# A change to a kernel

A Trainium2 kernel in Tile. Each change is traced through the code before it is run; then its result is given, and at the end why.

## The reference

~~~python
import numpy as np
import jax
import jax.numpy as jnp
def _softmax(x, axis=-1):
    return jax.nn.softmax(x, axis=axis)
def _gelu(x):
    return jax.nn.gelu(x, approximate=True)
def _silu(x):
    return jax.nn.silu(x)
def _sigmoid(x):
    return jax.nn.sigmoid(x)
def _layernorm(x, axis=-1, eps=1e-05):
    m = jnp.mean(x, axis=axis, keepdims=True)
    v = jnp.var(x, axis=axis, keepdims=True)
    return (x - m) / jnp.sqrt(v + eps)
def _scatter_add(tgt, idx, src, axis=0):
    return tgt.at[idx].add(src)
def _segment_sum(src, seg, n):
    return jax.ops.segment_sum(src, seg, n)
kernel_name = 'mk_adaln_d1_jaxref_r8_563a82'
def setup_inputs(seed: int=0):
    np.random.seed(seed)
    _w = jnp.asarray
    def _L0_attn_setup():
        import jax, jax.numpy as jnp
        import numpy as np
        D_HEAD = 64
        MASK_FILL = -1000000.0
        key = jax.random.key(seed)
        ks = jax.random.split(key, 5)
        batch, seq, d_model, n_heads, d_head = (4, 256, 128, 16, D_HEAD)
        bound_qkv = float(np.sqrt(6.0 / (d_model + n_heads * d_head)))
        bound_out = float(np.sqrt(6.0 / (d_head + n_heads * d_model)))
        return {'resid': jax.random.normal(ks[0], (batch, seq, d_model), dtype=jnp.float32), 'W_Q': jax.random.uniform(ks[1], (d_model, n_heads, d_head), jnp.float32, -bound_qkv, bound_qkv), 'W_K': jax.random.uniform(ks[2], (d_model, n_heads, d_head), jnp.float32, -bound_qkv, bound_qkv), 'W_V': jax.random.uniform(ks[3], (d_model, n_heads, d_head), jnp.float32, -bound_qkv, bound_qkv), 'W_out': jax.random.uniform(ks[4], (d_head, n_heads, d_model), jnp.float32, -bound_out, bound_out), 'b_out': jnp.zeros((d_model,), dtype=jnp.float32)}
    _L0_attn_in = _L0_attn_setup()
    def _L0_ffn_setup():
        import jax, jax.numpy as jnp
        import numpy as np
        from jax import lax
        D = 128
        H = 512
        E = 8
        TOPK = 2
        key = jax.random.key(seed)
        ks = jax.random.split(key, 7)
        s = 0.02
        return {'x': jax.random.normal(ks[0], (2, 256, D), dtype=jnp.float32), 'W1': jax.random.normal(ks[1], (E, D, H), dtype=jnp.float32) * s, 'b1': jnp.zeros((E, H), dtype=jnp.float32), 'W2': jax.random.normal(ks[2], (E, H, D), dtype=jnp.float32) * s, 'b2': jnp.zeros((E, D), dtype=jnp.float32), 'Wr': jax.random.normal(ks[3], (D, E), dtype=jnp.float32) * s, 'br': jnp.zeros((E,), dtype=jnp.float32)}
    _L0_ffn_in = _L0_ffn_setup()
    _L0_c = _w((lambda *s: np.random.randn(*s).astype(np.float32) * 0.05)(16, 128))
    _L0_wmod = _w((lambda *s: np.random.randn(*s).astype(np.float32) * 0.05)(128, 6 * 128) * 128 ** (-0.5))
    _d = {'L0_attn_resid': _L0_attn_in['resid'], 'L0_attn_W_Q': _L0_attn_in['W_Q'], 'L0_attn_W_K': _L0_attn_in['W_K'], 'L0_attn_W_V': _L0_attn_in['W_V'], 'L0_attn_W_out': _L0_attn_in['W_out'], 'L0_attn_b_out': _L0_attn_in['b_out'], 'L0_ffn_W1': _L0_ffn_in['W1'], 'L0_ffn_b1': _L0_ffn_in['b1'], 'L0_ffn_W2': _L0_ffn_in['W2'], 'L0_ffn_b2': _L0_ffn_in['b2'], 'L0_ffn_Wr': _L0_ffn_in['Wr'], 'L0_ffn_br': _L0_ffn_in['br'], 'L0_c': _L0_c, 'L0_wmod': _L0_wmod}
    _x0 = _d['L0_attn_resid']
    _d['L0_attn_resid'] = jax.random.normal(jax.random.fold_in(jax.random.key(seed), 1), (16, 512, 128), dtype=_x0.dtype)
    del _x0
    return _d
def reference(L0_attn_resid, L0_attn_W_Q, L0_attn_W_K, L0_attn_W_V, L0_attn_W_out, L0_attn_b_out, L0_ffn_W1, L0_ffn_b1, L0_ffn_W2, L0_ffn_b2, L0_ffn_Wr, L0_ffn_br, L0_c, L0_wmod):
    def _L0_attn_ref(resid, W_Q, W_K, W_V, W_out, b_out):
        import jax, jax.numpy as jnp
        import numpy as np
        D_HEAD = 64
        MASK_FILL = -1000000.0
        seq = resid.shape[1]
        d_head = W_Q.shape[-1]
        q = jnp.einsum('bsd,dhk->bshk', resid, W_Q)
        k = jnp.einsum('bsd,dhk->bshk', resid, W_K)
        v = jnp.einsum('bsd,dhk->bshk', resid, W_V)
        scores = jnp.einsum('bqhk,bkhd->bhqd', q, k.astype(q.dtype)) if False else jnp.einsum('bqhc,bshc->bhqs', q, k)
        scores = scores / jnp.sqrt(jnp.asarray(d_head, dtype=scores.dtype))
        causal_mask = jnp.triu(jnp.ones((seq, seq), dtype=bool), k=1)
        scores = jnp.where(causal_mask, MASK_FILL, scores)
        probs = jax.nn.softmax(scores, axis=-1)
        z = jnp.einsum('bhqs,bshc->bqhc', probs, v)
        out = jnp.einsum('bqhc,chd->bqd', z, W_out) + b_out
        return out
    def _L0_ffn_ref(x, W1, b1, W2, b2, Wr, br):
        import jax, jax.numpy as jnp
        import numpy as np
        from jax import lax
        D = 128
        H = 512
        E = 8
        TOPK = 2
        B, S, _ = x.shape
        xf = x.reshape(-1, D)
        logits = xf @ Wr + br
        topv, _ = lax.top_k(logits, TOPK)
        thresh = topv[:, TOPK - 1:TOPK]
        masked = jnp.where(logits >= thresh, logits, -jnp.inf)
        weights = jax.nn.softmax(masked, axis=-1)
        h = jax.nn.gelu(jnp.einsum('td,edh->eth', xf, W1) + b1[:, None, :], approximate=False)
        expert_out = jnp.einsum('eth,ehd->etd', h, W2) + b2[:, None, :]
        out = jnp.einsum('etd,te->td', expert_out, weights)
        return out.reshape(B, S, D)
    x = L0_attn_resid
    mod = (_silu(L0_c) @ L0_wmod).reshape(L0_c.shape[0], 6, 1, -1)
    sa, ca, ga, sb, cb, gb = (mod[:, 0], mod[:, 1], mod[:, 2], mod[:, 3], mod[:, 4], mod[:, 5])
    ga = (2 * (ga >= 0) - 1) * jnp.maximum(jnp.abs(ga), 0.25)
    gb = (2 * (gb >= 0) - 1) * jnp.maximum(jnp.abs(gb), 0.25)
    h = _layernorm(x, axis=-1) * (1 + ca) + sa
    x = x + ga * _L0_attn_ref(h, L0_attn_W_Q, L0_attn_W_K, L0_attn_W_V, L0_attn_W_out, L0_attn_b_out)
    h = _layernorm(x, axis=-1) * (1 + cb) + sb
    x = x + gb * _L0_ffn_ref(h, L0_ffn_W1, L0_ffn_b1, L0_ffn_W2, L0_ffn_b2, L0_ffn_Wr, L0_ffn_br)
    return x
_drawn_inputs = setup_inputs
def setup_inputs(seed=0):
    import zlib
    import numpy as np
    out = dict(_drawn_inputs(seed))
    spreads = {'L0_attn_b_out': (0.0, 0.338),
     'L0_ffn_b1': (0.0, 0.8),
     'L0_ffn_b2': (0.0, 0.487),
     'L0_ffn_br': (0.0, 0.46)}
    factors = {'L0_attn_W_Q': 8.0,
     'L0_attn_W_K': 8.0,
     'L0_attn_W_V': 4.134,
     'L0_attn_W_out': 4.081,
     'L0_ffn_W1': 5.97,
     'L0_ffn_W2': 5.39,
     'L0_ffn_Wr': 3.655}
    for name, (base, spread) in spreads.items():
        noise = np.random.default_rng([zlib.crc32(name.encode()), seed]).standard_normal(out[name].shape)
        drawn = base * np.exp(spread * noise) if base else spread * noise
        out[name] = jnp.asarray(drawn.astype(out[name].dtype))
    for name, factor in factors.items():
        out[name] = (out[name] * factor).astype(out[name].dtype)
    return out
~~~

## The kernel

This version passes the check below. Parts that the changes do not touch are left out, as marked.

~~~python
from contextlib import ExitStack
import concourse.bass as bass
import concourse.tile as tile
from concourse import mybir
from concourse._compat import with_exitstack
from concourse.bass import ts
from concourse.masks import make_causal_mask, make_identity
FP = mybir.dt.float32
I32 = mybir.dt.int32
AF = mybir.ActivationFunctionType
ALU = mybir.AluOpType
AX = mybir.AxisListType
P = 128
# ... lines 14 to 16 left out
def kernel_body(
# ... lines 18 to 33 left out
    out: bass.AP,
):
    nc = tc.nc
    B, S, D = resid.shape
    NH, DH = w_q.shape[1:]
    E, _, HID = w1.shape
    assert D == P and 2 * DH == P and S == 512 and NH == 16 and E == 8
    NT = S // P
    NP = NH // 2
    VH = 2 if NH * DH > 512 else 1
# ... lines 44 to 56 stand in the diff
    work = ctx.enter_context(tc.tile_pool(name="work", bufs=2))
    small = ctx.enter_context(tc.tile_pool(name="small", bufs=3))
    ring = ctx.enter_context(tc.tile_pool(name="ring", bufs=4, space=bass.MemoryType.PSUM))
    def banks(name):
        return ring.tile([P, 2, 512], FP, tag="ring", name=name)
    def bank(name):
        return banks(name)[:, 0, :]
    rt = ctx.enter_context(tc.tile_pool(name="rt", bufs=1))
    dram = ctx.enter_context(tc.tile_pool(name="dram", bufs=1, space=bass.MemoryType.DRAM))
# ... lines 66 to 68 left out
    class Pinned:
        last, free = None, []
        def behind(self, ins, others):
            for other in others:
                tc.add_manual_dep(
# ... lines 74 to 76 left out
                    reason="program order",
                )
        def call(self, name, free, *args, **kw):
            made = getattr(nc.gpsimd, name)(*args, **kw)
            self.behind(made.ins, [self.last] if self.last else [])
            if free:
                self.free.append(made.ins)
            else:
                self.behind(made.ins, self.free)
                self.last, self.free = made.ins, []
            return made
# ... lines 88 to 98 left out
    wmod_sb = work.tile([P, 6, D], FP, tag="pT", name="wmod_sb")
# ... lines 100 to 127 left out
    nc.scalar.activation(sg, c_sb, AF.Exp, scale=-1.0)
# ... lines 129 to 131 left out
    ps = bank("ps_scT")
# ... lines 133 to 135 left out
    ps = bank("ps_mod")
# ... lines 137 to 141 left out
    ps = bank("ps_gate")
# ... lines 143 to 156 left out
    ps = bank("ps_ss")
# ... lines 158 to 163 left out
        ps = bank(f"ps_{name}_{b}")
# ... lines 165 to 171 left out
    def gate_a(b):
        copy = gate_rows(b, 0, "ga")
        evictions.append(lambda: gates.update({b: copy()}))
    ps = bank("ps_b1")
    nc.tensor.transpose(ps[:, : E * NHC], b1_sb, ident[: E * NHC, : E * NHC])
# ... lines 177 to 186 stand in the diff
        for k in range(NHC):
            nc.sync.dma_start(
                out=wall[:, HID + k * D : HID + (k + 1) * D].rearrange("(e p) d -> e p d", p=P),
                in_=w2[:, k * P : (k + 1) * P, :],
            )
        nc.sync.dma_start(
            out=wall[:, HID + NHC * D : HID + NHC * D + D].rearrange("(e p) d -> e p d", p=P),
            in_=b2.unsqueeze(1).to_broadcast([E, P, D]),
        )
        nc.sync.dma_start(
            out=wall[:, ROWW - NHC :].rearrange("(e p) k -> p e k", p=P),
            in_=b1T.rearrange("p (e k) -> p e k", k=NHC),
# ... lines 199 to 206 stand in the diff
    nc.gpsimd.affine_select(
        out=after, in_=after, pattern=[[-1, P]], base=0, channel_multiplier=1,
        compare_op=ALU.is_ge, fill=1.0,
# ... lines 210 to 225 stand in the diff
        x = x_tiles[b]
        n = f"{b}_{which}"
        st = small.tile([P, NT, nc.vector.BN_STATS_DIM], FP, tag="st", name=f"st_{n}", bufs=2)
        mv = small.tile([P, NT, nc.vector.BN_AGGR_DIM], FP, tag="mv", name=f"mv_{n}", bufs=2)
        for t in range(NT):
            nc.vector.bn_stats(out=st[:, t, :], in_=x[:, t, :])
            nc.vector.bn_aggr(out=mv[:, t, :], in_=st[:, t, :])
        rstd = small.tile([P, NT], FP, tag="rstd", name=f"rstd_{n}", bufs=2)
        nc.vector.tensor_scalar_add(rstd, mv[:, :, 1], EPS)
        xn = work.tile([P, NT, D], FP, tag="xn", name=f"xn_{n}")
        xn_tiles[b, which] = (xn, mv, rstd)
    def deviation(b, which):
        _, _, rstd = xn_tiles[b, which]
# ... lines 239 to 245 left out
    def transposed(b, hT):
        xn, _, _ = xn_tiles.pop((b, 0))
        ps = bank(f"ps_hT_{b}")
# ... lines 249 to 254 left out
    def modulation_rows(b):
        ps = bank(f"ps_row_{b}")
        nc.tensor.matmul(ps[:, : 2 * D], ident[:, b : b + 1].to_broadcast([P, P]), shift_scale, start=True, stop=True)
        row = small.tile([P, 2 * D], FP, tag="row", name=f"row_{b}", bufs=2)
# ... lines 259 to 261 left out
    h2_rows = {b: dram.tile([S, D], FP, name=f"h2_rows_{b}") for b in range(B)}
# ... lines 263 to 265 left out
    def kept(a):
        return a.rearrange("(p t) d -> p t d", p=P)
    offs = {}
    def offset(b):
        _, mv, rstd = xn_tiles[b, 1]
        offs[b] = small.tile([P, NT], FP, tag="off", name=f"off_{b}", bufs=2)
        nc.vector.scalar_tensor_tensor(offs[b], mv[:, :, 0], -1.0, rstd, ALU.mult, ALU.mult)
    def second_norm(b):
        x = x_tiles[b]
        xn, _, rstd = xn_tiles.pop((b, 1))
        row = row_tiles.pop(b)
        off = offs.pop(b)
# ... lines 278 to 281 left out
        full = [P, NT, D]
# ... lines 283 to 287 left out
    hT1 = {}
# ... lines 289 to 294 left out
        ps = banks(f"ps_qk_{b}_{n}")
        nc.tensor.matmul(ps[:, 0, :], wq_sb[:, ts(n, P)], hT1[b], start=True, stop=True)
        nc.tensor.matmul(ps[:, 1, :], wk_sb[:, ts(n, P)], hT1[b], start=True, stop=True)
        qk = work.tile([P, 2, S], FP, tag="qk", name=f"qk_{b}_{n}")
# ... lines 299 to 304 left out
        ps = banks(f"ps_v_{b}_{vh}_{half_of}")
# ... lines 306 to 313 left out
        qk = qk_tiles[b, n]
        ps = banks(f"sc_{b}_{n}_{tiles[0]}")
        width = sum((i + 1) * P for i in tiles)
        p = work.tile([P, 2, width], FP, tag=f"p_{tiles[0]}", name=f"p_{b}_{n}_{tiles[0]}")
        off = 0
# ... lines 319 to 329 left out
        ps, p, r = p_tiles[b, n, i]
# ... lines 331 to 346 left out
        _, p, r = p_tiles[b, n, i]
        nmax, den, _ = stats[b, n, i]
# ... lines 349 to 353 left out
        _, p, r = p_tiles[b, n, i]
        _, den, rden = stats.pop((b, n, i))
# ... lines 356 to 360 left out
            pT_tiles[b, n] = work.tile([P, 2, NT, S], FP, tag="pT", name=f"pT_{b}_{n}")
        pT = pT_tiles[b, n]
        ps = banks(f"ps_pT_{b}_{n}_{tiles[0]}")
        copies = []
        off = 0
# ... lines 366 to 383 left out
        v, pT = v_tiles[b, n // (NP // VH)], pT_tiles.pop((b, n))
        col = n % (NP // VH) * P
        ps = bank(f"ps_z_{b}_{n}")
# ... lines 387 to 398 left out
    def attend(cur, prev, nxt, first=(), middle=(), last=()):
# ... lines 400 to 438 left out
        ps = bank(f"ps_o_{b}_{half_of}")
# ... lines 440 to 452 left out
        ps = attn_out.pop((b, half_of))
# ... lines 454 to 460 left out
    def attended(b):
        x = x_tiles[b]
        ga = gates.pop(b)
        o = attn_sum.pop(b)
        gpsimd.tensor_tensor(o, o, ga.unsqueeze(1).to_broadcast([P, NT, D]), ALU.mult)
        gpsimd.tensor_tensor(x, x, o, ALU.add)
    logit_banks = {}
    def logits(b):
        ps = bank(f"ps_r_{b}")
# ... lines 470 to 494 stand in the diff
        for t in range(NT):
            nc.vector.max(top[:, t, :], lg[:, t, :])
        nc.vector.tensor_tensor(wt, lg, top[:, :, 0:1].to_broadcast(full), ALU.subtract)
        nc.scalar.activation(wt, wt, AF.Exp)
        nc.vector.tensor_tensor(sel, lg, top[:, :, 1:2].to_broadcast(full), ALU.is_ge)
        nc.vector.tensor_mul(wt, wt, sel)
        nc.vector.tensor_reduce(den, wt, AX.X, ALU.add)
        nc.vector.reciprocal(den, den)
        nc.vector.tensor_tensor(wt, wt, den.unsqueeze(2).to_broadcast(full), ALU.mult)
    def first_hT(b):
        hT1[b] = work.tile([P, S], FP, tag="hT1", name=f"hT1_{b}")
# ... lines 506 to 508 left out
        ps = bank(f"ps_hT2_{b}")
# ... lines 510 to 521 left out
    def finishing(b):
        return [
# ... lines 524 to 529 left out
            lambda: layernorm(b, 1),
            lambda: deviation(b, 1),
            lambda: offset(b),
            lambda: second_norm(b),
            lambda: second_hT(b),
# ... lines 535 to 672 stand in the diff
    def weight_block(k):
        blocks[k] = work.tile([P, 3, ROWW], FP, tag="pT", name=f"wexp_{k}")
        for j in range(3):
            if 3 * k + j < len(TILES):
                g, s = TILES[3 * k + j]
                row = nc.values_load(
                    groups[g].rows_of[0:1, s : s + 1],
                    engines=(ET.SP,),
                    min_val=0,
                    max_val=(E - 1) * P,
                    skip_runtime_bounds_check_because="the expert's number is clamped",
                )
                nc.sync.dma_start(out=blocks[k][:, j, :], in_=wall[bass.ds(row, P), :])
    def slot_weights(k):
# ... lines 687 to 716 stand in the diff
            nc.scalar.activation(
                hid[:, j, :], parts[j], AF.Gelu, bias=wts[:, ROWW - NHC + j : ROWW - NHC + j + 1]
            )
        return hid
# ... lines 721 to 729 stand in the diff
                    hid[:, j, ts(c, P)],
                    wts[:, HID + j * D : HID + (j + 1) * D],
                    start=(j == 0),
# ... lines 733 to 748 stand in the diff
                out=ys[g],
                out_offset=bass.IndirectOffsetOnAxis(ap=to_rows[k][:, c : c + 1], axis=0),
                in_=y_blocks[k // YB][:, k % YB, c, :],
                in_offset=None,
# ... lines 753 to 760 stand in the diff
        hid = {}
        for k in range(n + 1):
            if k % 2 == 0 and k + 6 < n:
                slot_load(k + 6)
            if k < n:
                hid[k] = slot_hidden(k, hT.pop(k))
            if k + 1 < n:
                hT[k + 1] = slot_rows(k + 1)
            if k > 1:
                slot_send(k - 2)
            if k > 0:
                slot_out(k - 1, hid.pop(k - 1))
            if k % 3 == 0 and 0 < k and k + 3 < n:
                weight_block(k // 3 + 1)
# ... lines 775 to 804 stand in the diff
        e = 3 * len(dense_blocks)
        m = min(3, E - e)
        if m <= 0:
            return
        wts = work.tile([P, 3, ROWW], FP, tag="pT", name=f"dense_w_{e}_{len(blocks)}")
        for j in range(m):
            nc.sync.dma_start(out=wts[:, j, :], in_=wall[(e + j) * P : (e + j + 1) * P, :])
        dense_blocks.append(wts)
    def dense_hidden(e, wts, hT):
        halves = []
        for k in range(0, NHC, 2):
            hid = work.tile([P, 2, S], FP, tag=("qk", "p_3")[k // 2], name=f"dense_hid_{e}_{k}")
# ... lines 817 to 820 left out
            for j in range(2):
                at = ROWW - NHC + k + j
# ... lines 823 to 825 left out
        ps = bank(f"ps_de_{e}")
# ... lines 827 to 847 left out
    def dense(b, hT, x, wt):
        gb = gate_rows(b, 1, "gb")()
        y = work.tile([P, NT, D], FP, tag="o", name=f"dense_y_{b}", bufs=1)
        nc.vector.memset(y, 0.0)
        hid = {}
        while len(dense_blocks) < 2:
            dense_block()
        for e in range(E + 1):
            if e < E:
                hid[e] = dense_hidden(e, dense_blocks[e // 3][:, e % 3, :], hT)
            if e > 0:
                dense_out(e - 1, dense_blocks[(e - 1) // 3][:, (e - 1) % 3, :], hid.pop(e - 1), wt, y)
            if e and e % 3 == 0:
                dense_block()
            yield
        dense_blocks.clear()
        nc.vector.tensor_tensor(y, y, gb.unsqueeze(1).to_broadcast([P, NT, D]), ALU.mult)
        nc.vector.tensor_tensor(y, y, x, ALU.add)
        nc.sync.dma_start(out=in_rows(out[b]), in_=y)
    def dense_rest(b):
        h = work.tile([P, NT, D], FP, tag="hT1", name=f"rest_h_{b}")
        nc.sync.dma_start(out=h, in_=kept(h2_rows[b]))
        x = work.tile([P, NT, D], FP, tag="x", name=f"rest_x_{b}", bufs=3)
        nc.sync.dma_start(out=x, in_=in_rows(out[b]))
        hT = work.tile([P, S], FP, tag="hT2", name=f"rest_hT_{b}", bufs=1)
        ps = bank(f"ps_rest_{b}")
# ... lines 874 to 883 stand in the diff
                return
    for part in starting(0):
# ... lines 886 to 892 stand in the diff
        nxt = pairs[at + 1] if at + 1 < len(pairs) else None
        first, middle, last = [], [], []
        if n == 0 and b + 1 < B and b + 1 not in x_tiles:
            load_x(b + 1)
        if (b, n) == (0, 2):
            lay_out()
        if b + 1 < B:
            ln, dev, norm, hT, v0, v1 = starting(b + 1)
            middle += {2: [ln]}.get(n, [])
            last += {2: [dev], 4: [norm]}.get(n, [])
            first += {5: [hT], 6: [v0], 7: [v1]}.get(n, [])
        if n in (0, 4):
            first.append(lambda b=b, n=n: project_v(b, 1, n // 4))
        if b:
            ga, o0, o1, add0, add1, row, ln, dev, off, norm, hT, lg, wt = finishing(b - 1)
# ... lines 908 to 970 stand in the diff
    some = const.tile([P, 1], I32, name="some")
    nc.vector.tensor_copy(some, ps[:, 0:1])
    with tc.If(nc.values_load(some[0:1, 0:1], min_val=0, max_val=P) > 0):
        for b in range(B):
            dense_rest(b)
# ... lines 976 to 991 left out
_OUTS = [((16, 512, 128), "float32")]
def kernel(**inputs):
# ... lines 994 to 1000 left out
    for name in _INS:
        a = _np.ascontiguousarray(inputs[name])
        arrays[f"in_{name}_dram"] = a
        args.append(nc.dram_tensor(f"in_{name}_dram", a.shape, _mybir.dt.from_np(a.dtype), kind="ExternalInput").ap())
    for i, (shape, dtype) in enumerate(_OUTS):
        dt = _mybir.dt.from_np(_np.dtype(dtype))
        args.append(nc.dram_tensor(f"out_{i}_dram", shape, dt, kind="ExternalOutput").ap())
# ... lines 1008 to 1010 left out
    got = tuple(r.results[0][f"out_{i}_dram"] for i in range(len(_OUTS)))
    return got[0]
~~~

## The check

Each version is built for the chip and then run in the instruction-level simulator with its race detector on. The run must end, and the outputs must be finite and agree with the reference within bounds. A version can fail by a data race, a semaphore race, a deadlock, NaN or inf, wrong values, a read of memory that it has not written, or a refusal by the build. The simulator fills memory that was never written with NaN and refuses most reads of bytes that still belong to an earlier tile. Tile gives a tile its slot at its first write; tiles of one tag take their slots in the order in which the code first writes them, while other ready work may be reordered; a deadlock over slots is found when the kernel is built.

## Change 1, to the kernel above

~~~diff
--- before.py
+++ after.py
@@ -44,13 +44,15 @@
     VW = NH * DH // VH
     NHC = HID // P
     LAST = B - 1
-    GROUPS = [list(range(0, 11)), list(range(11, B))]
+    GROUPS = [list(range(0, B - 2)), [B - 2, B - 1]]
     GROUP_OF = {b: g for g, members in enumerate(GROUPS) for b in members}
-    TT = 256
-    C = TT // P
+    TT = [256, 128]
+    C = [n // P for n in TT]
     NO_ROW = 1 << 24
-    GT = [len(members) * NT for members in GROUPS]
-    NST = [2 * n * P // TT + E - 1 for n in GT]
+    def tiles_after(g, elements):
+        return 2 * elements * S // TT[g] + E - 1
+    NST = [tiles_after(g, len(members)) for g, members in enumerate(GROUPS)]
+    FRESH = [S // n for n in TT]
     ROWW = HID + NHC * D + D + NHC
     QSCALE = 1.0 / float(DH) ** 0.5
     const = ctx.enter_context(tc.tile_pool(name="const", bufs=1))
@@ -177,10 +179,10 @@
     b1T = const.tile([P, E * NHC], FP, name="b1T")
     nc.vector.tensor_copy(b1T, ps[:, : E * NHC])
     wall = dram.tile([E * P, ROWW], FP, name="wall")
-    empty = const.tile([P, C, D + 1], FP, name="empty")
+    empty = const.tile([P, max(C), D + 1], FP, name="empty")
     nc.gpsimd.memset(empty, 0.0)
     nc.gpsimd.memset(empty.bitcast(I32)[:, :, D : D + 1], NO_ROW)
-    hs = [dram.tile([NST[g] * TT, D + 1], FP, name=f"hs_{g}") for g in range(len(GROUPS))]
+    hs = [dram.tile([NST[g] * TT[g], D + 1], FP, name=f"hs_{g}") for g in range(len(GROUPS))]
     ys = [dram.tile([2 * len(members) * S, D], FP, name=f"ys_{g}") for g, members in enumerate(GROUPS)]
     def lay_out():
         nc.sync.dma_start(out=wall[:, :HID], in_=w1.rearrange("e d h -> (e d) h"))
@@ -199,8 +201,11 @@
         )
         for g in range(len(GROUPS)):
             nc.sync.dma_start(
-                out=hs[g].rearrange("(s p c) d -> p s (c d)", p=P, c=C),
-                in_=empty.rearrange("p c d -> p (c d)").unsqueeze(1).to_broadcast([P, NST[g], C * (D + 1)]),
+                out=hs[g].rearrange("(s p c) d -> p s (c d)", p=P, c=C[g]),
+                in_=empty[:, : C[g], :]
+                .rearrange("p c d -> p (c d)")
+                .unsqueeze(1)
+                .to_broadcast([P, NST[g], C[g] * (D + 1)]),
             )
     after = const.tile([P, P], FP, name="after")
     nc.gpsimd.memset(after, 0.0)
@@ -210,16 +215,16 @@
     )
     ones = const.tile([P, P], FP, name="ones")
     nc.gpsimd.memset(ones, 1.0)
-    full_tiles = [n * P // TT for n in GT]
-    tile_rows = const.tile([P, max(full_tiles)], FP, name="tile_rows")
-    nc.gpsimd.iota(tile_rows, pattern=[[TT, max(full_tiles)]], base=0, channel_multiplier=0,
-                   allow_small_or_imprecise_dtypes=True)
-    slot_no = const.tile([P, max(NST)], FP, name="slot_no")
-    nc.gpsimd.iota(slot_no, pattern=[[1, max(NST)]], base=0, channel_multiplier=0,
-                   allow_small_or_imprecise_dtypes=True)
-    part_no = const.tile([P, 1], FP, name="part_no")
-    nc.gpsimd.iota(part_no, pattern=[[0, 1]], base=0, channel_multiplier=1,
-                   allow_small_or_imprecise_dtypes=True)
+    tile_rows = [const.tile([P, NST[g]], FP, name=f"tile_rows_{g}") for g in range(len(GROUPS))]
+    for g in range(len(GROUPS)):
+        nc.gpsimd.iota(tile_rows[g], pattern=[[TT[g], NST[g]]], base=0, channel_multiplier=0,
+                       allow_small_or_imprecise_dtypes=True)
+    over_e = const.tile([P, NT, E], FP, name="over_e")
+    nc.gpsimd.memset(over_e, 1.0)
+    nc.gpsimd.memset(over_e[:, :, 0:1], 0.0)
+    over_t = const.tile([P, E, NT + 1], FP, name="over_t")
+    nc.gpsimd.memset(over_t, 1.0)
+    nc.gpsimd.memset(over_t[:, :, 0:1], 0.0)
     xn_tiles = {}
     evictions = []
     def layernorm(b, which):
@@ -470,25 +475,16 @@
         for t in range(NT):
             nc.tensor.matmul(ps[:, ts(t, E)], hT2[b][:, ts(t, P)], wr_sb, start=True, stop=True)
         logit_banks[b] = ps
-    most = const.tile([P, 1], FP, name="most")
-    nc.vector.memset(most, 0.0)
-    class Group:
-        def __init__(self, g, tiles):
-            self.wt = rt.tile([P, tiles, E], FP, tag="wt", name=f"wt_{g}")
-            self.sel = rt.tile([P, tiles, E], FP, tag="sel", name=f"sel_{g}")
-            self.more = rt.tile([P, tiles, E], FP, tag=f"more_{g}", name=f"more_{g}")
-    groups = {}
+    more = const.tile([P, B * NT, E], FP, name="more")
+    weight = const.tile([P, 2, B * NT], FP, name="weight")
+    chosen_by = {}
     def weights(b):
         ps = logit_banks.pop(b)
         lg = small.tile([P, NT, E], FP, tag="lg", name=f"lg_{b}", bufs=2)
         top = small.tile([P, NT, 8], FP, tag="top", name=f"top_{b}", bufs=2)
         den = small.tile([P, NT], FP, tag="rd", name=f"rd_{b}", bufs=2)
-        g = GROUP_OF[b]
-        if g not in groups:
-            groups[g] = Group(g, GT[g])
-        at = b - GROUPS[g][0]
-        at = slice(at * NT, (at + 1) * NT)
-        wt, sel = groups[g].wt[:, at, :], groups[g].sel[:, at, :]
+        wt, sel = (small.tile([P, NT, E], FP, tag=what, name=f"{what}_{b}", bufs=2) for what in ("wt", "sel"))
+        chosen_by[b] = wt, sel
         full = [P, NT, E]
         ps3 = ps[:, : NT * E].rearrange("p (t e) -> p t e", e=E)
         nc.vector.tensor_tensor(lg, ps3, br_sb.unsqueeze(1).to_broadcast(full), ALU.add)
@@ -535,138 +531,152 @@
             lambda: logits(b),
             lambda: weights(b),
         ]
-    def route(g):
-        G, gt, nst = groups[g], GT[g], NST[g]
-        wt, sel = G.wt, G.sel
-        full = [P, gt, E]
-        def tmp(name):
-            return rt.tile([P, gt, E], FP, tag=name, name=f"{name}_{g}")
-        nth, nth2 = tmp("nth"), tmp("nth2")
-        src, dst = sel, nth
-        for step in (1, 2, 4):
-            nc.vector.tensor_copy(dst[:, :, :step], src[:, :, :step])
-            nc.vector.tensor_tensor(dst[:, :, step:], src[:, :, step:], src[:, :, : E - step], ALU.add)
-            src, dst = dst, (nth2 if dst is nth else nth)
-        nth = src
+    class Group:
+        def __init__(self, g):
+            def state(name, shape):
+                t = rt.tile(shape, FP, tag=f"{name}_{g}", name=f"{name}_{g}")
+                nc.vector.memset(t, 0.0)
+                return t
+            self.counts = state("counts", [P, E, NT + 1])
+            self.held = state("held", [P, E])
+            self.shift = state("shift", [P, E])
+            self.fresh = state("fresh", [P, E + 1])
+            self.expert = state("expert", [P, NST[g]])
+    groups = {}
+    slots_of = {}
+    def route(b):
+        g = GROUP_OF[b]
+        at = slice(b * NT, (b + 1) * NT)
+        full, both = [P, NT, E], [P, 2, NT, E]
+        def tmp(name, shape, dtype=FP, bufs=1):
+            return rt.tile(shape, dtype, tag=name, name=f"{name}_{b}", bufs=bufs)
+        kept_tiles = {}
+        def choose():
+            if g not in groups:
+                groups[g] = Group(g)
+            wt, sel = chosen_by[b]
+            nth = tmp("nth", full)
+            flat = "p t e -> p (t e)"
+            nc.vector.tensor_tensor_scan(
+                nth.rearrange(flat), over_e.rearrange(flat), sel.rearrange(flat), 0.0, ALU.mult, ALU.add
+            )
+            chosen = kept_tiles["chosen"] = tmp("chosen", both, bufs=2)
+            for r in range(2):
+                nc.vector.scalar_tensor_tensor(chosen[:, r], nth, 1.0 + r, sel, ALU.is_equal, ALU.mult)
+            nc.vector.scalar_tensor_tensor(more[:, at, :], nth, 2.0, wt, ALU.is_gt, ALU.mult)
+            two = kept_tiles["two"] = tmp("two", full)
+            nc.vector.tensor_tensor(two, chosen[:, 0], chosen[:, 1], ALU.add)
+        def count():
+            ps = kept_tiles["ps"] = bank(f"ps_count_{b}")
+            flat = kept_tiles["two"].rearrange("p t e -> p (t e)")
+            for k, m in enumerate((after, ones)):
+                nc.tensor.matmul(ps[:, k * NT * E : (k + 1) * NT * E], m, flat, start=True, stop=True)
+        def rank():
+            G = groups[g]
+            before, whole = (
+                kept_tiles["ps"][:, k * NT * E : (k + 1) * NT * E].rearrange("p (t e) -> p t e", e=E)
+                for k in range(2)
+            )
+            nc.vector.tensor_copy(G.counts[:, :, 1:], whole.rearrange("p t e -> p e t"))
+            upto = kept_tiles["upto"] = tmp("upto", [P, E, NT + 1])
+            flat = "p e t -> p (e t)"
+            nc.vector.tensor_tensor_scan(
+                upto.rearrange(flat), over_t.rearrange(flat), G.counts.rearrange(flat), 0.0, ALU.mult, ALU.add
+            )
+            pos = kept_tiles["pos"] = tmp("pos", full)
+            nc.vector.tensor_tensor(pos, before, upto[:, :, :NT].rearrange("p e t -> p t e"), ALU.add)
+        def extend():
+            G = groups[g]
+            now = kept_tiles["upto"][:, :, NT]
+            lack = tmp("lack", [P, E])
+            nc.vector.tensor_tensor(lack, now, G.held, ALU.subtract)
+            need = tmp(f"need_{g}", [P, E, FRESH[g]])
+            wide = [P, E, FRESH[g]]
+            nc.vector.tensor_tensor(
+                need,
+                lack.unsqueeze(2).to_broadcast(wide),
+                tile_rows[g][:, : FRESH[g]].unsqueeze(1).to_broadcast(wide),
+                ALU.is_gt,
+            )
+            new = G.fresh[:, 1:]
+            nc.vector.tensor_reduce(new, need, AX.X, ALU.add)
+            nc.vector.tensor_scalar_mul(new, new, float(TT[g]))
+            ends = kept_tiles["ends"] = tmp("ends", [P, E + 1])
+            nc.vector.tensor_tensor_scan(ends, ones[:, : E + 1], G.fresh, 0.0, ALU.mult, ALU.add)
+            to_new = kept_tiles["to_new"] = tmp("to_new", [P, E])
+            nc.vector.tensor_tensor(to_new, ends[:, :E], G.held, ALU.subtract)
+            back = kept_tiles["back"] = tmp("back", [P, E])
+            nc.vector.tensor_tensor(back, G.shift, to_new, ALU.subtract)
+        def place():
+            G = groups[g]
+            pos = kept_tiles["pos"]
+            room = tmp("room", full)
+            nc.vector.tensor_tensor(room, pos, G.held.unsqueeze(1).to_broadcast(full), ALU.is_lt)
+            nc.vector.tensor_tensor(room, room, kept_tiles["back"].unsqueeze(1).to_broadcast(full), ALU.mult)
+            nc.vector.tensor_tensor(pos, pos, kept_tiles["to_new"].unsqueeze(1).to_broadcast(full), ALU.add)
+            nc.vector.tensor_tensor(pos, pos, room, ALU.add)
+        def pick():
+            wt, _ = chosen_by.pop(b)
+            chosen = kept_tiles["chosen"]
+            part = tmp("part", both)
+            nc.vector.tensor_tensor(part, chosen, kept_tiles["pos"].unsqueeze(1).to_broadcast(both), ALU.mult)
+            where = tmp("where", [P, 2, NT])
+            nc.vector.tensor_reduce(where, part, AX.X, ALU.add)
+            slots_of[b] = tmp("slot", [P, 2, NT], I32, bufs=2)
+            nc.vector.tensor_copy(slots_of[b], where)
+            nc.vector.tensor_tensor(part, chosen, wt.unsqueeze(1).to_broadcast(both), ALU.mult)
+            nc.vector.tensor_reduce(weight[:, :, at], part, AX.X, ALU.add)
+        def carry_on():
+            G = groups[g]
+            ends, new = kept_tiles["ends"], G.fresh[:, 1:]
+            past = tmp(f"past_{g}", [P, NST[g], E])
+            wide = [P, NST[g], E]
+            nc.vector.tensor_tensor(
+                past,
+                tile_rows[g].unsqueeze(2).to_broadcast(wide),
+                ends[:, 1:].unsqueeze(1).to_broadcast(wide),
+                ALU.is_ge,
+            )
+            add = tmp(f"add_{g}", [P, NST[g]])
+            nc.vector.tensor_reduce(add, past[:, :, : E - 1], AX.X, ALU.add)
+            nc.vector.tensor_tensor(G.expert, G.expert, add, ALU.add)
+            nc.vector.scalar_tensor_tensor(
+                G.expert, past[:, :, E - 1], 1.0 - E, G.expert, ALU.mult, ALU.add
+            )
+            moved = tmp("moved", [P, E])
+            nc.vector.scalar_tensor_tensor(moved, new, 0.0, kept_tiles["back"], ALU.is_gt, ALU.mult)
+            nc.vector.tensor_tensor(G.shift, G.shift, moved, ALU.subtract)
+            nc.vector.tensor_tensor(G.held, G.held, new, ALU.add)
+            nc.vector.tensor_copy(G.counts[:, :, 0:1], kept_tiles["upto"][:, :, NT:])
+            nc.vector.tensor_copy(G.fresh[:, 0:1], ends[:, E:])
+            if b == GROUPS[g][-1]:
+                G.rows_of = rt.tile([P, NST[g]], I32, tag=f"rows_of_{g}", name=f"rows_of_{g}")
+                nc.vector.tensor_scalar_mul(G.rows_of, G.expert, float(P))
+        return [choose, count, rank, extend, place, pick, carry_on]
+    def scattering(b):
+        g = GROUP_OF[b]
+        rows = [work.tile([P, NT, D + 1], FP, tag="rows", name=f"rows_{b}_{r}") for r in range(2)]
+        for r in range(2):
+            nc.sync.dma_start(out=rows[r][:, :, :D], in_=kept(h2_rows[b]))
         yield
-        first, second = tmp("first"), tmp("second")
-        nc.vector.scalar_tensor_tensor(first, nth, 1.0, sel, ALU.is_equal, ALU.mult)
-        nc.vector.scalar_tensor_tensor(second, nth, 2.0, sel, ALU.is_equal, ALU.mult)
-        nc.vector.scalar_tensor_tensor(G.more, nth, 2.0, wt, ALU.is_gt, ALU.mult)
-        any_more = rt.tile([P, 1], FP, tag="any_more", name=f"any_more_{g}")
-        nc.vector.tensor_reduce(any_more, G.more.rearrange("p t e -> p (t e)"), AX.X, ALU.max)
-        nc.vector.tensor_max(most, most, any_more)
-        yield
-        two, pos = nth, dst
-        nc.vector.tensor_tensor(two, first, second, ALU.add)
-        flat = two.rearrange("p t e -> p (t e)")
-        yield
-        ps = banks(f"ps_count_{g}")
-        ps_before, ps_all = ps[:, 0, :], ps[:, 1, :]
-        nc.tensor.matmul(ps_before[:, : gt * E], after, flat, start=True, stop=True)
-        nc.tensor.matmul(ps_all[:, : gt * E], ones, flat, start=True, stop=True)
-        carry = rt.tile([P, E, gt], FP, tag="carry", name=f"carry_{g}")
-        nc.vector.memset(carry, 1.0)
-        nc.vector.memset(carry[:, :, 0:1], 0.0)
-        carry = carry.rearrange("p e t -> p (e t)")
-        tot = rt.tile([P, E, gt], FP, tag="tot", name=f"tot_{g}")
-        nc.vector.tensor_copy(tot, ps_all[:, : gt * E].rearrange("p (t e) -> p e t", e=E))
-        yield
-        upto = rt.tile([P, E, gt], FP, tag="upto", name=f"upto_{g}")
-        nc.vector.tensor_tensor_scan(
-            upto.rearrange("p e t -> p (e t)"),
-            carry,
-            tot.rearrange("p e t -> p (e t)"),
-            0.0,
-            ALU.mult,
-            ALU.add,
-        )
-        yield
-        need = rt.tile([P, E, full_tiles[g]], FP, tag="need", name=f"need_{g}")
-        wide = [P, E, full_tiles[g]]
-        nc.vector.tensor_tensor(
-            need,
-            upto[:, :, gt - 1 : gt].to_broadcast(wide),
-            tile_rows[:, : full_tiles[g]].unsqueeze(1).to_broadcast(wide),
-            ALU.is_gt,
-        )
-        tiles_of = rt.tile([P, E], FP, tag="tiles_of", name=f"tiles_of_{g}")
-        nc.vector.tensor_reduce(tiles_of, need, AX.X, ALU.add)
-        end = rt.tile([P, E], FP, tag="end", name=f"end_{g}")
-        nc.vector.tensor_tensor_scan(end, ones[:, :E], tiles_of, 0.0, ALU.mult, ALU.add)
-        yield
-        past = rt.tile([P, nst, E], FP, tag="past", name=f"past_{g}")
-        wide = [P, nst, E]
-        nc.vector.tensor_tensor(
-            past,
-            slot_no[:, :nst].unsqueeze(2).to_broadcast(wide),
-            end.unsqueeze(1).to_broadcast(wide),
-            ALU.is_ge,
-        )
-        expert = rt.tile([P, nst], FP, tag="expert", name=f"expert_{g}")
-        nc.vector.tensor_reduce(expert, past, AX.X, ALU.add)
-        yield
-        nc.vector.tensor_scalar(expert, expert, float(E - 1), float(P), ALU.min, ALU.mult)
-        G.rows_of = rt.tile([P, nst], I32, tag=f"rows_of_{g}", name=f"rows_of_{g}")
-        nc.vector.tensor_tensor(G.rows_of, expert, part_no.to_broadcast([P, nst]), ALU.add)
-        yield
-        start = rt.tile([P, E], FP, tag="start", name=f"start_{g}")
-        nc.vector.tensor_tensor(start, end, tiles_of, ALU.subtract)
-        nc.vector.tensor_scalar_mul(start, start, float(TT))
-        nc.vector.tensor_tensor(upto, upto, tot, ALU.subtract)
-        nc.vector.tensor_tensor(upto, upto, start.unsqueeze(2).to_broadcast([P, E, gt]), ALU.add)
-        yield
-        nc.vector.tensor_tensor(
-            pos,
-            ps_before[:, : gt * E].rearrange("p (t e) -> p t e", e=E),
-            upto.rearrange("p e t -> p t e"),
-            ALU.add,
-        )
-        G.slot = rt.tile([P, 2, gt], I32, tag="slot", name=f"slot_{g}", bufs=2)
-        G.weight = rt.tile([P, 2, gt], FP, tag="weight", name=f"weight_{g}", bufs=2)
-        slot = rt.tile([P, 2, gt], FP, tag="slotf", name=f"slotf_{g}")
-        for r, chosen in enumerate((first, second)):
-            nc.vector.tensor_tensor(two, pos, chosen, ALU.mult)
-            nc.vector.tensor_reduce(slot[:, r, :], two, AX.X, ALU.add)
-            nc.vector.tensor_tensor(two, wt, chosen, ALU.mult)
-            nc.vector.tensor_reduce(G.weight[:, r, :], two, AX.X, ALU.add)
-            yield
-        nc.vector.tensor_copy(G.slot, slot)
-        G.routed = True
-    def scattering(g):
-        G = groups[g]
-        rows = {}
-        todo = [(b, r) for b in GROUPS[g] for r in range(2)]
-        def load(b, r):
-            rows[b, r] = work.tile([P, NT, D + 1], FP, tag="rows", name=f"rows_{b}_{r}")
-            nc.sync.dma_start(out=rows[b, r][:, :, :D], in_=kept(h2_rows[b]))
-        def number(b, r):
+        for r in range(2):
             gpsimd.iota(
-                rows[b, r].bitcast(I32)[:, :, D],
+                rows[r].bitcast(I32)[:, :, D],
                 pattern=[[1, NT]],
                 base=((b - GROUPS[g][0]) * 2 + r) * S,
                 channel_multiplier=NT,
             )
-        def send(b, r, t):
-            i = (b - GROUPS[g][0]) * NT + t
-            ins = gpsimd.call(
-                "indirect_dma_start",
-                True,
-                out=hs[g],
-                out_offset=bass.IndirectOffsetOnAxis(ap=G.slot[:, r, i : i + 1], axis=0),
-                in_=rows[b, r][:, t, :],
-                in_offset=None,
-            )
-            tc.declare_no_dep(ins.ins, group=f"scatter_{g}", reason="rows of their own")
-            tc.add_to_no_dep_group(f"scatter_{g}", ins.ins)
-        load(*todo[0])
-        for k, (b, r) in enumerate(todo):
             for t in range(NT):
-                if t == 0:
-                    number(b, r)
-                if t == 2 and k + 1 < len(todo):
-                    load(*todo[k + 1])
-                send(b, r, t)
+                ins = gpsimd.call(
+                    "indirect_dma_start",
+                    True,
+                    out=hs[g],
+                    out_offset=bass.IndirectOffsetOnAxis(ap=slots_of[b][:, r, t : t + 1], axis=0),
+                    in_=rows[r][:, t, :],
+                    in_offset=None,
+                )
+                tc.declare_no_dep(ins.ins, group=f"scatter_{g}", reason="rows of their own")
+                tc.add_to_no_dep_group(f"scatter_{g}", ins.ins)
                 yield
     TILES = [(g, s) for g in range(len(GROUPS)) for s in range(NST[g])]
     blocks = {}
@@ -687,30 +697,32 @@
         return blocks[k // 3][:, k % 3, :]
     row_blocks = {}
     def slot_load(k):
-        row_blocks[k] = work.tile([P, 2, C, D + 1], FP, tag=("p_2", "p_1")[k // 2 % 2], name=f"hrow_{k}")
+        row_blocks[k] = work.tile([P, 2, max(C), D + 1], FP, tag=("p_2", "p_1")[k // 2 % 2], name=f"hrow_{k}")
         for j in range(2):
             if k + j < len(TILES):
                 g, s = TILES[k + j]
                 nc.sync.dma_start(
-                    out=row_blocks[k][:, j],
-                    in_=hs[g][s * TT : (s + 1) * TT, :].rearrange("(p c) d -> p c d", c=C),
+                    out=row_blocks[k][:, j, : C[g]],
+                    in_=hs[g][s * TT[g] : (s + 1) * TT[g], :].rearrange("(p c) d -> p c d", c=C[g]),
                 )
     to_rows = {}
     def slot_rows(k):
+        g, _ = TILES[k]
         h = row_blocks[k // 2 * 2][:, k % 2]
         ps = bank(f"ps_hs_{k}")
-        for c in range(C):
+        for c in range(C[g]):
             nc.tensor.transpose(ps[:, ts(c, P)], h[:, c, :D], ident)
-        hT = work.tile([P, TT], FP, tag="hT1", name=f"hsT_{k}")
-        nc.vector.tensor_copy(hT, ps[:, :TT])
-        to_rows[k] = small.tile([P, C], I32, tag="to_rows", name=f"to_rows_{k}", bufs=6)
-        nc.vector.tensor_copy(to_rows[k], h.bitcast(I32)[:, :, D])
+        hT = work.tile([P, TT[g]], FP, tag="hT1", name=f"hsT_{k}")
+        nc.vector.tensor_copy(hT, ps[:, : TT[g]])
+        to_rows[k] = small.tile([P, C[g]], I32, tag="to_rows", name=f"to_rows_{k}", bufs=16)
+        nc.vector.tensor_copy(to_rows[k], h.bitcast(I32)[:, : C[g], D])
         return hT
     def slot_hidden(k, hT):
+        n = TT[TILES[k][0]]
         wts = slot_weights(k)
-        hid = work.tile([P, NHC, TT], FP, tag="p_3", name=f"hid_{k}")
+        hid = work.tile([P, NHC, n], FP, tag="p_3", name=f"hid_{k}")
         ps = banks(f"ps_h_{k}")
-        parts = [ps[:, j // 2, j % 2 * TT : (j % 2 + 1) * TT] for j in range(NHC)]
+        parts = [ps[:, j // 2, j % 2 * n : (j % 2 + 1) * n] for j in range(NHC)]
         for j in range(NHC):
             nc.tensor.matmul(parts[j], wts[:, ts(j, P)], hT, start=True, stop=True)
         for j in range(NHC):
@@ -721,9 +733,10 @@
     y_blocks = {}
     YB = 4
     def slot_out(k, hid):
+        n = C[TILES[k][0]]
         wts = slot_weights(k)
         ps = bank(f"ps_e_{k}")
-        for c in range(C):
+        for c in range(n):
             for j in range(NHC):
                 nc.tensor.matmul(
                     ps[:, ts(c, D)],
@@ -733,16 +746,19 @@
                     stop=(j == NHC - 1),
                 )
         if k % YB == 0:
-            y_blocks[k // YB] = work.tile([P, YB, C, D], FP, tag="qk", name=f"yrow_{k // YB}")
+            y_blocks[k // YB] = work.tile([P, YB, max(C), D], FP, tag="qk", name=f"yrow_{k // YB}")
         nc.vector.tensor_tensor(
-            y_blocks[k // YB][:, k % YB],
-            ps[:, : C * D].rearrange("p (c d) -> p c d", d=D),
-            wts[:, HID + NHC * D : HID + NHC * D + D].unsqueeze(1).to_broadcast([P, C, D]),
+            y_blocks[k // YB][:, k % YB, :n],
+            ps[:, : n * D].rearrange("p (c d) -> p c d", d=D),
+            wts[:, HID + NHC * D : HID + NHC * D + D].unsqueeze(1).to_broadcast([P, n, D]),
             ALU.add,
         )
+    sent = {}
+    fetched_by = []
     def slot_send(k):
         g, _ = TILES[k]
-        for c in range(C):
+        sent[k] = []
+        for c in range(C[g]):
             ins = gpsimd.call(
                 "indirect_dma_start",
                 True,
@@ -753,8 +769,11 @@
                 bounds_check=2 * len(GROUPS[g]) * S - 1,
                 oob_is_err=False,
             )
+            sent[k].append(ins.ins)
             tc.declare_no_dep(ins.ins, group=f"result_{g}", reason="rows of their own")
             tc.add_to_no_dep_group(f"result_{g}", ins.ins)
+            for fetch_ins in fetched_by:
+                tc.declare_no_dep(ins.ins, fetch_ins, reason="rows of elements that are complete")
     def slots():
         n = len(TILES)
         hT = {0: slot_rows(0)}
@@ -775,30 +794,34 @@
             yield k
         slot_send(n - 1)
     got_tiles = {}
-    def fetch(b, tag):
+    def fetch(b):
         g = GROUP_OF[b]
         i = b - GROUPS[g][0]
         x = work.tile([P, NT, D], FP, tag="zT", name=f"x2_{b}", bufs=NP + 2)
         nc.sync.dma_start(out=x, in_=kept(x_rows[b]))
-        got = work.tile([P, 2, NT, D], FP, tag=tag, name=f"got_{b}")
-        nc.sync.dma_start(
-            out=got, in_=ys[g][2 * i * S : 2 * (i + 1) * S, :].rearrange("(r p t) d -> p r t d", r=2, p=P)
-        )
+        got = work.tile([P, 2, NT, D], FP, tag="v", name=f"got_{b}")
+        rows = ys[g][2 * i * S : 2 * (i + 1) * S, :].rearrange("(r p t) d -> p r t d", r=2, p=P)
+        if g == 0:
+            ins = gpsimd.dma_start(out=got, in_=rows).ins
+            for k in range(tiles_after(0, i + 1), len(TILES)):
+                for late in sent.get(k, ()):
+                    tc.declare_no_dep(ins, late, reason="rows of elements that are not complete")
+            fetched_by.append(ins)
+        else:
+            nc.sync.dma_start(out=got, in_=rows)
         got_tiles[b] = x, got
-    def combine(b, adder):
+    def combine(b):
         x, got = got_tiles.pop(b)
-        g = GROUP_OF[b]
-        G = groups[g]
         gb = gate_rows(b, 1, "gb")()
         y = work.tile([P, NT, D], FP, tag="zT", name=f"y_{b}", bufs=NP + 2)
         for t in range(NT):
-            i = (b - GROUPS[g][0]) * NT + t
-            nc.scalar.activation(y[:, t, :], got[:, 0, t, :], AF.Identity, scale=G.weight[:, 0, i : i + 1])
+            i = b * NT + t
+            nc.scalar.activation(y[:, t, :], got[:, 0, t, :], AF.Identity, scale=weight[:, 0, i : i + 1])
             nc.vector.scalar_tensor_tensor(
-                y[:, t, :], got[:, 1, t, :], G.weight[:, 1, i : i + 1], y[:, t, :], ALU.mult, ALU.add
+                y[:, t, :], got[:, 1, t, :], weight[:, 1, i : i + 1], y[:, t, :], ALU.mult, ALU.add
             )
         nc.vector.tensor_tensor(y, y, gb.unsqueeze(1).to_broadcast([P, NT, D]), ALU.mult)
-        adder.tensor_tensor(y, y, x, ALU.add)
+        (gpsimd if b == LAST - 1 else nc.vector).tensor_tensor(y, y, x, ALU.add)
         nc.sync.dma_start(out=in_rows(out[b]), in_=y)
     dense_blocks = []
     def dense_block():
@@ -874,10 +897,10 @@
         for t in range(NT):
             nc.tensor.transpose(ps[:, ts(t, P)], h[:, t, :], ident)
         nc.scalar.copy(hT, ps)
-        g = GROUP_OF[b]
-        at = (b - GROUPS[g][0]) * NT
-        for _ in dense(b, hT, x, groups[g].more[:, at : at + NT, :]):
+        for _ in dense(b, hT, x, more[:, b * NT : (b + 1) * NT, :]):
             pass
+    routes = {}
+    scatters = []
     def take(tasks, n):
         for _ in range(n):
             if next(tasks, tasks) is tasks:
@@ -886,7 +909,6 @@
         part()
     project_qk(0, 0)
     evict()
-    routing = scattered = iter(())
     pairs = [(b, n) for b in range(B) for n in range(NP)]
     for at, (b, n) in enumerate(pairs):
         prev = pairs[at - 1] if at else None
@@ -908,63 +930,60 @@
             first += {0: [ga], 1: [o0], 2: [o1], 3: [row], 5: [hT], 6: [lg]}.get(n, [])
             middle += {3: [ln], 4: [off]}.get(n, [])
             last += {1: [add0], 2: [add1], 3: [dev], 4: [norm], 6: [wt]}.get(n, [])
-            for g, members in enumerate(GROUPS):
-                if b - 1 == members[-1] and n == 7:
-                    routing = route(g)
-                    if g == 0:
-                        scattered = scattering(g)
-        middle.append(lambda: take(routing, 1))
-        last.append(lambda: take(routing, 1))
-        if 0 in groups and hasattr(groups[0], "routed") and n not in (2, 4):
-            last.append(lambda n=n: take(scattered, 3 if n == 3 else 5))
-        if at == len(pairs) - 1:
-            take(scattered, 1000)
-            slot_load(0)
-            slot_load(2)
+        if n == 7 and b:
+            routes[b - 1] = route(b - 1)
+            last.append(routes[b - 1].pop(0))
+        if b > 1:
+            parts = routes[b - 2]
+            if n == 0:
+                first.append(parts.pop(0))
+            if n in (0, 1, 2, 3, 5):
+                last.append(parts.pop(0))
+            if n == 3:
+                last.append(lambda b=b: scatters.append(scattering(b - 2)) or next(scatters[-1]))
+            if n > 4:
+                last.append(lambda: take(scatters[-1], 3))
         attend((b, n), prev, nxt, first, middle, last)
     weight_block(0)
+    slot_load(0)
+    slot_load(2)
     attend(None, pairs[-1], None)
     slot_load(4)
     ends = finishing(LAST)
     for _ in range(5):
         ends.pop(0)()
         evict()
-    ends.insert(5, lambda: None)
-    scattered = None
-    ready = list(GROUPS[0])
-    fetched = []
+    row, ln, dev, off, norm, hT, lg, wt = ends
+    steps = {0: [row, ln], 1: [dev], 2: [off, norm], 4: [hT], 5: [lg], 6: [wt]}
+    for k, part in enumerate(routes[LAST - 1]):
+        steps.setdefault(max(k - 1, 0), []).append(part)
+    routes[LAST] = route(LAST)
+    for k, part in enumerate(routes[LAST]):
+        steps.setdefault(7 + k, []).append(part)
     for at in slots():
         evict()
         if at == 0:
             weight_block(1)
-        if ends:
-            ends.pop(0)()
-            if at == 0 or at == 2:
-                ends.pop(0)()
-            if not ends:
-                routing = route(1)
-        else:
-            take(routing, 2)
-        if hasattr(groups[1], "routed") and at < NST[0]:
-            if scattered is None:
-                scattered = scattering(1)
-            take(scattered, 2)
-        if at == NST[0] - 8:
-            take(scattered, 1000)
-        if at >= NST[0] + 4 and at % 2 == 0:
-            if len(fetched) > 1:
-                combine(fetched.pop(0), nc.vector)
-            if ready:
-                fetched.append(ready.pop(0))
-                fetch(fetched[-1], "v")
-    for b in fetched:
-        combine(b, nc.vector)
-    for k, b in enumerate(GROUPS[1]):
-        fetch(b, ("v", "pT")[k % 2])
-        if k:
-            combine(GROUPS[1][k - 1], gpsimd)
-    combine(LAST, gpsimd)
+        for part in steps.pop(at, ()):
+            part()
+        if at in (6, 15):
+            scatters.append(scattering(LAST - 1 if at == 6 else LAST))
+            next(scatters[-1])
+        if at > 6 and at != 15:
+            take(scatters[-1], 1)
+        b, part = divmod(at - tiles_after(0, 1) - 4, S * 2 // TT[0])
+        if 0 <= b < len(GROUPS[0]):
+            if part == 0:
+                fetch(b)
+            if part == 3:
+                combine(b)
+    for b in GROUPS[1]:
+        fetch(b)
+    for b in GROUPS[1]:
+        combine(b)
     in_order.__exit__(None, None, None)
+    most = small.tile([P, 1], FP, tag="rd", name="most", bufs=2)
+    nc.vector.tensor_reduce(most, more.rearrange("p t e -> p (t e)"), AX.X, ALU.max)
     nc.vector.tensor_scalar(most, most, 0.0, None, ALU.is_gt)
     ps = bank("ps_most")
     nc.tensor.matmul(ps[:, 0:1], ones, most, start=True, stop=True)
~~~

### Trace

1. Hunks in order.
- Constants: `GROUPS` becomes 14 + 2 elements, `TT = [256, 128]`, `C = [2, 1]`, `NST` through `tiles_after`, `FRESH = [2, 4]`.
- `empty`, `hs`, `lay_out`: sized per group.
- Constants in SBUF: `tile_rows` per group, `over_e`, `over_t`; `slot_no`, `part_no` go.
- `weights`: `wt`, `sel` move to `small`; `more`, `weight` become const tiles over all elements.
- `route(b)`: seven parts per element with running state in `Group`; one ring bank instead of two.
- `scattering(b)`: per element, two `rows` tiles.
- Slot functions: sizes per group, `to_rows` with 16 buffers, `sent`/`fetched_by` no-dependency declarations.
- `fetch`/`combine`: group 0 fetched on the Pool queue during the slots.
- Main loop and tail: new schedule; `most` taken at the end.

2. Sizes. `tiles_after(0, 14)` = 14*1024/256 + 7 = 63; `tiles_after(1, 2)` = 16 + 7 = 23; 86 tiles in all. Can an expert need more? The sum of eight ceilings over 1024*i rows is at most 4i + floor(8*255/256) = 4i + 7, and for 128-row tiles 8i + 7. Both match, so `hs[0]` (16128 rows) and `hs[1]` (2944 rows) hold every slot.

3. `choose`. `over_e` is 0 at e = 0, so the scan restarts for each token and `nth` is an inclusive count of `sel`. `chosen[:, 0]` and `chosen[:, 1]` are the first and second selected experts; `sel` has at least two, so each token gets exactly two rows. `more` gets `(nth > 2) * wt`, and all 64 columns are written by elements 0 to 15 before `most` reduces them.

4. `count` and `rank`. Two matmuls, 32 columns each, share one bank, each `start=True, stop=True`. Does the second clear the first? The Trainium skill's PSUM page says that the first-matmul flag clears only written bits, not data, and nothing accumulates here. `counts` column 0 is the carry, `over_t` is 0 there, so `upto[:, :, t]` is the carry plus earlier tiles, and `upto[:, :, NT]` is the new total. `pos` has one PSUM input and one SBUF input, which VectorE permits.

5. `extend`. One element gives an expert at most 512 rows, and `held` is never below the previous total, so `lack` is at most 512. Thresholds 0, 256 (or 0, 128, 256, 384) give at most two (four) tiles: enough. `ends` starts with `fresh[:, 0]`, the running total, then one entry per expert; `to_new = ends[e] - held`.

6. `place`. A row with `pos < held` gets `pos + to_new + back = pos + shift`; one above gets `pos - held + ends[e]`, the start of its new tiles. Is `shift` right for the old partial tile? `moved` is nonzero only where `new > 0`, and then `shift - back` is `to_new`. Open rows always lie in the last tile of the last allocation, which is contiguous. First element: held 0, shift 0, every row new. Slots stay unique, so the scatter declaration is true.

7. `carry_on`. For a new tile of expert e, `past` counts e ends; old tiles get 0; tiles beyond get 7 and then -7 from the `1.0 - E` term. So each tile is assigned once, and unused ones stay 0. `rows_of` is `expert * 128`, at most 896. `held`, `shift` and `fresh` are updated after `place` has read them. Group 0's `rows_of` appears with element 13.

8. Main-loop pops. `choose` at n = 7; `count` at the next n = 0, `rank` in that `last`, then `extend` 1, `place` 2, `pick` 3, `carry_on` 5: seven. The scatter generator starts at n = 3 with its loads, and 9 takes at n = 5, 6, 7 cover 8 sends. For b = 15 this completes element 13, so `weight_block(0)` and `slot_load(0)` after the loop follow the routing and the scatters in code.

9. Could the ring deadlock? `ps_count` is held from `first` to `last` of n = 0, beside `project_v` and `ga`. At n = 6 the kernel already holds `logits` from `first` to `last`, beside one `project_v`. Here there is one more bank that an eviction frees. The body of `attend`, where evictions fall, is left out; the printed lines show at most three of four slots taken by these parts, and no cycle.

10. Tail. Element 14 has six parts left, at steps 0, 0, 1, 2, 3, 4; element 15 uses 7 to 13, after `wt` at 6. Scatter of 14 starts at 6 with sends at 7 to 14, exactly eight. Scatter of 15 starts at 15, sends at 16 to 23. The first `hs[1]` tile is 63, loaded at k = 56 by `slot_load(62)`; the first group 1 weights are block 21, at k = 60. Both come after.

11. Mixed tiles. Row block 62 holds a 2-chunk tile and a 1-chunk tile; writes and reads are both cut at `C[g]`. `to_rows`, `hid`, `parts` and `y_blocks[15]` use the tile's own size, so no unwritten column is read. Unused `hs` rows hold `NO_ROW`, skipped by the bounds check. `to_rows` live range is about three tiles, under 16.

12. The early fetch. `fetch(b)` runs at `at = 15 + 4b`, when `slot_send` has been coded up to tile 13 + 4b. Element b's rows lie in the first `tiles_after(0, b + 1)` = 4b + 11 tiles, last index 4b + 10. For b = 0: needs 0 to 10, sent 0 to 13. For b = 13: needs 0 to 62, sent to 65. Are needed sends dropped from the dependencies? Only `range(tiles_after(0, i + 1), ...)` is excluded; those tiles hold rows of later elements, or none. Sends after the fetch are at index 4b + 14 or more, so they write other rows too. Real writers keep their tracked dependency, which matters since the Trainium skill's DMA page says that the same queue does not order a DMA that reads what an earlier DMA wrote.

13. Does the Pool wrapper accept `dma_start` and return `.ins`? Its lines are left out; `call` uses `getattr(nc.gpsimd, name)` and returns `made`. How the builder treats a program-order edge beside a no-dependency declaration on the same pair is not shown.

14. `got` in tag "v": fetch at 15 + 4b, combine at 18 + 4b, so one is live; the two of group 1 are fetched together, and two slots of `work` suffice. `y` and `x` have ten `zT` slots. `weight` is complete for b long before. `most` takes an `rd` slot after all `den` uses, and is written before it is read.

15. Space: the large [P, tiles, E] `rt` tiles shrink to [P, 4, 8]; the growth is `more` at 2 KiB and small items. No concern.

16. Weighing. No printed line gives a fault; the arithmetic of allocation and of completion agrees at both ends. The riskiest access is the early read of `ys[0]`, closed by `for k in range(tiles_after(0, i + 1), len(TILES))` together with the bound 4i + 7. Residual risk is the ring at n = 0 and builder checks in unseen lines. The forecast is a pass.

Verdict before the run: it passes the check (chance of passing: 75 in 100).

### Result

The version passed the check.

## Why change 1 passed

A near version produced NaN or inf:

~~~text
NonfiniteError: ys_1_158 has 16384 nan elements, 12.5%
~~~

From that version to this one:

~~~diff
--- before.py
+++ after.py
@@ -944,6 +944,4 @@
             if n > 4:
                 last.append(lambda: take(scatters[-1], 3))
-        if at == len(pairs) - 1:
-            first.append(lambda: take(scatters[-1], 10))
         attend((b, n), prev, nxt, first, middle, last)
     weight_block(0)
@@ -969,8 +967,8 @@
         for part in steps.pop(at, ()):
             part()
-        if at in (6, 14):
+        if at in (6, 15):
             scatters.append(scattering(LAST - 1 if at == 6 else LAST))
             next(scatters[-1])
-        if at > 6 and at not in (14, 15):
+        if at > 6 and at != 15:
             take(scatters[-1], 1)
         b, part = divmod(at - tiles_after(0, 1) - 4, S * 2 // TT[0])
~~~

The place most easily broken is the count of `scattering` steps that the tail takes for element 14. The generator yields once after its two loads, then once after each of 2 x 4 = 8 sends. `next(scatters[-1])` at `at` = 6 uses up the first yield, so eight more takes are needed, and they must come before a new generator becomes `scatters[-1]`. The line `if at in (6, 15):` with `if at > 6 and at != 15:` gives takes at 7 to 14, exactly eight; element 15 then gets 16 to 23, long before group 1's rows are loaded at slot 56.

The near version had `if at in (6, 14):` and `if at > 6 and at not in (14, 15):`. Its takes for element 14 stop at 13, which is seven. The eighth send (r = 1, t = 3) is never issued. Its 128 slots in `hs[1]` keep `NO_ROW`, the bounds check skips them, and 128 rows of `ys[1]` stay unwritten. The message fits: 128 x 128 = 16384 elements, 12.5% of the 1024 x 128 that one element's `fetch` reads. The message does not name the element; 14 follows from the count. The deciding rule comes from the code: a generator left before its last yield drops its remaining sends.

On a chip. No chip run of this version is shown, and a pass in the simulator leaves that open.

The trace in hindsight. The forecast was right. Step 10 decided it: "sends at 7 to 14, exactly eight" is the very count that the near version misses by one, and its 16 to 23 for element 15 also recounts. Two side remarks are inexact, and neither bears on the result: step 15 calls `more` growth, but it replaces `more_0` and `more_1`, whose 44 and 20 columns are the same 64; and in step 7 `place` reads only `held` of the three, since `extend` is what reads `shift` and `fresh` and it also writes `fresh[:, 1:]`. Step 11's statement that `NO_ROW` rows are skipped explains why a lost send shows as unwritten `ys` rows.

Step 9 (evictions inside `attend`) and step 13 (the wrapper's `dma_start` and the overlapping declarations) rested on left-out lines. The pass settles both for the build and the simulator: no slot deadlock was found and the builder accepted the calls.

To carry over. When a generator of DMA sends is advanced one step per loop trip and then replaced by the next generator, count its yields, the starting `next` included, against the trips before the replacement. A missing trip silently drops a send.
